# A change to a kernel

A Trainium2 kernel in raw Bass. Each change is traced through the code before it is run; then its result is given, and at the end why.

## The inputs

The reference program's inputs, by name, type and shape:

~~~text
x: float32 [32, 64, 512]
ctx_1024: float32 [32, 1601, 512]
L0_xattn_w_sim: float32 [1536]
L0_xattn_b_sim: float32 [1]
L0_xattn_W_qv: float32 [2048, 512]
L0_xattn_b_qv: float32 [512]
L0_attn_decay: float32 [512]
L0_attn_Wr: float32 [512, 512]
L0_attn_br: float32 [512]
L0_attn_Wg: float32 [512, 512]
L0_attn_bg: float32 [512]
L0_attn_Wo: float32 [512, 512]
L0_attn_bo: float32 [512]
L0_attn_ln_w: float32 [512]
L0_attn_ln_b: float32 [512]
L0_ffn_gate_w: float32 [8, 512]
L0_ffn_gate_up_proj: float32 [8, 512, 1024]
L0_ffn_down_proj: float32 [8, 512, 512]
~~~

## The kernel

This version passes the check below. Parts that the changes do not touch are left out, as marked.

~~~python
from contextlib import ExitStack
import concourse.bass as bass
from concourse import mybir
F32 = mybir.dt.float32
F32R = mybir.dt.float32r
BF16 = mybir.dt.bfloat16
I32 = mybir.dt.int32
U32 = mybir.dt.uint32
ALU = mybir.AluOpType
ACT = mybir.ActivationFunctionType
AX = mybir.AxisListType
P = 128
# ... lines 13 to 15 left out
        self.B, self.L, self.D = x.shape
# ... lines 17 to 19 left out
        self.C = self.D // P
        self.PAIRS = self.N // P
# ... lines 22 to 35 left out
Q = 32
# ... lines 37 to 48 left out
def turn(bank, name, p, step):
    if step == "first":
        return FIRST_TURNS[bank].index(name)
    order = LAST_TURNS if step == "last" else FULL_TURNS
    return len(FIRST_TURNS[bank]) + p * len(FULL_TURNS[bank]) + order[bank].index(name)
def before(p):
# ... lines 55 to 61 stand in the diff
    sems = []
    with ExitStack() as stack:
        def sb(name, shape, dt=F32):
            return stack.enter_context(nc.sbuf_tensor(name, shape, dt))
        def sem(name):
            sems.append(nc.alloc_semaphore(name=name))
            return sems[-1]
        ctx_two = [[x2[:, b * TWO:(b + 1) * TWO, :] for b in range(2)], [sb(f"ctx_two{b}", [P, TWO, D]) for b in range(2)]]
        ctx_one = [sb(f"ctx_one{b}", [P, ONE, D]) for b in range(2)]
        qr = x2[:, 2 * TWO:2 * TWO + C, :].rearrange("p c (e i) -> p (c e) i", e=QUADS)
# ... lines 72 to 76 left out
        xb = [sb(f"xb{s}", [P, D]) for s in range(2)]
# ... lines 78 to 112 left out
        T = [stack.enter_context(nc.psum_tensor(f"T{s}", [P, 512], F32)) for s in range(2)]
        O = stack.enter_context(nc.psum_tensor("O", [P, 512], F32))
        Y = stack.enter_context(nc.psum_tensor("Y", [P, 512], F32))
# ... lines 116 to 121 left out
        ctx_one_in = [sem(f"ctx_one_in{i}") for i in range(len(PARTS_ONE))]
# ... lines 123 to 129 stand in the diff
        rstd_ready, nr_ready = sem("rstd_ready"), sem("nr_ready")
# ... lines 131 to 154 left out
        x1_ready = sem("x1_ready")
        def first(p):
            return isinstance(p, int) and p == 0
# ... lines 158 to 176 left out
        def _(sp):
# ... lines 178 to 192 left out
            with nc.allow_non_contiguous_dma(reason="two small weight vectors, a column for each block of 32"):
                for a in range(QUADS):
                    rows = slice(a * Q, (a + 1) * Q)
# ... lines 196 to 211 left out
            def step(p, s, load, store):
                nxt = p + 1 if isinstance(p, int) else sp.snap(p + 1)
                if load:
                    after = p + 2 if isinstance(p, int) else sp.snap(p + 2)
                if store:
                    prev = p - 1 if isinstance(p, int) else sp.snap(p - 1)
                    sp.wait_ge(x1_ready, p)
                    sp.dma_start(x1[prev], xb[1 - s][:]).then_inc(x1_out, 16)
# ... lines 220 to 229 left out
            with sp.Fori(0, (PAIRS - 4) // 2) as i:
                step(2 * i + 1, 1, True, True)
                step(2 * i + 2, 0, True, True)
            step(PAIRS - 3, 1, True, True)
            step(PAIRS - 2, 0, False, True)
            sp.wait_ge(av_done, PAIRS - 1)
            sp.wait_ge(x1_out, 16 * (PAIRS - 2))
            ahead.load(sp)
# ... lines 238 to 245 stand in the diff
                pool.memset(ctx_one[b][64:96, ONE - 1, :], 0.0).then_inc(tail_zero, 1)
# ... lines 247 to 263 left out
            def body(p, s, step, loads):
                f = p + 1
                if step == "full":
                    if first(p):
                        pool.wait_ge(wqv_in, 32)
                    own_weights(p, 0)
                    own_weights(p, 1)
                if step != "last":
                    if later(f, 2):
                        pool.wait_ge(x1_out, 16 * (f - 1))
                    pool.wait_ge(x_in, 16 * (f + 1))
                    pool.tensor_tensor(xb[1 - s if step != "first" else 0][:], x_sb[:], bqv_b[:], ALU.add).then_inc(xb_ready, 1)
                if step == "full":
                    own_weights(p, 2)
                    own_weights(p, 3)
                if loads is not None:
                    power(f + 1)
# ... lines 281 to 284 left out
        def _(pe):
# ... lines 286 to 292 left out
            def turn_probs(q, p, step):
# ... lines 294 to 297 left out
                for i in range(n):
                    pos = AV_ORDER[n0 + i]
                    rows = tile_rows(pos)
# ... lines 301 to 308 left out
            def spread_queries(f, fs):
                pe.wait_ge(hcT_ready, f + 1)
                for e in range(QUADS):
                    rows = slice(e * Q, (e + 1) * Q)
# ... lines 313 to 333 left out
            def values(p, s, step):
                pe.wait_ge(hqh_ready, p)
                for n, pos in enumerate(AV_ORDER):
# ... lines 337 to 345 left out
                    for b in range(2):
                        rows = tile_rows(pos)
                        src, i = context(s, b, pos)
# ... lines 349 to 406 left out
        def _(act):
            copy = nc.scalar.copy
# ... lines 409 to 421 left out
            def queries(f, e):
                act.wait_ge(q_full, QUADS * f + e + 1)
                for c in range(C):
                    k = c * QUADS + e
                    act.activation(qr[:, k, :], S[:, e, c * P:(c + 1) * P], ACT.Identity,
                                   scale=w3R[:, k:k + 1], bias=w2R[:, k:k + 1]).then_inc(q_ready, 1)
            def body(p, s, step, loads):
# ... lines 429 to 464 left out
                if front:
# ... lines 466 to 470 left out
                    def exp(i, a0, a1, pos, n, w):
                        act.activation(probs4[:, a0:a1, pos:pos + n, 0:w], S4[:, a0:a1, pos:pos + n, 0:w], ACT.Exp, bias=nmx[:, 0:1],
                                       accum_out=z4[:, i:i + 1]).then_inc(exp_done, 1)
# ... lines 474 to 478 left out
                    drain_probs(act, copy, 1, p, step)
                    drain_probs(act, copy, 2, p, step)
                    drain_probs(act, copy, 3, p, step)
                if loads is not None:
                    tokens(f + 1, s if back else 1)
            for e in range(QUADS):
                rows = slice(e * Q, (e + 1) * Q)
                act.copy(spread[rows, :].rearrange("p (a s) -> p a s", a=QUADS),
                         ident[rows, None, rows].to_broadcast([Q, QUADS, Q])).then_inc(spread_ready, 1)
# ... lines 488 to 491 left out
        def _(dve):
            copy = nc.vector.tensor_copy
            dve.wait_ge(const_in, 176)
            def norm_stats(f):
# ... lines 496 to 500 left out
                dve.bn_aggr(mv[:], stats[:]).then_inc(stat_done, 1)
# ... lines 502 to 510 stand in the diff
                if loads is not None:
                    dve.wait_ge(ctx_two_in[fs], 32 * loads)
# ... lines 513 to 534 left out
            def body(p, s, step, loads):
                front, back = step != "last", step != "first"
                f, fs = p + 1, (1 - s) if back else 0
                if front:
                    dve.wait_ge(hc_ready, f + 1)
                    dve.wait_ge(tcol_ready, f)
                    dve.tensor_tensor_reduce(out=f3[:].rearrange("p c i -> p (c i)"), in0=tok_rows[:], in1=w1_b[:], scale=1.0, scalar=0.0,
                                             op0=ALU.mult, op1=ALU.add, accum_out=s1[:]).then_inc(s1_ready, 1)
# ... lines 543 to 592 left out
                if front:
# ... lines 594 to 596 left out
                    if loads is not None:
                        turn_ahead(f + 1, s if back else 1, loads, (0,))
                    drain_probs(dve, copy, 0, p, step)
# ... lines 600 to 603 left out
                    dve.reciprocal(rz[:], zsum[:]).then_inc(rz_ready, 1)
# ... lines 605 to 611 stand in the diff
                dve.tensor_tensor(f3[:], hcT[s][:], T[0][:].rearrange("p (c i) -> p c i", c=C),
# ... lines 613 to 618 left out
def make_identity(nc, ident):
    with nc.semaphore("ident_zero") as ident_zero, nc.Block() as block:
        @block.gpsimd
        def _(pool):
            pool.memset(ident[:], 0.0).then_inc(ident_zero, 1)
# ... lines 624 to 626 left out
class RecurrenceWeights:
    def __init__(self, nc, sh, Wr, Wo, decay, ln_w, ln_b, bo, gate_w, stack):
        def sb(name, shape):
            return stack.enter_context(nc.sbuf_tensor(name, shape, F32))
        self.Wr, self.Wo = (sb(n, [P, sh.C, sh.D]) for n in ("wr_rows", "wo_rows"))
        self.ln_w, self.ln_b, self.bo = (sb(n, [P, sh.D]) for n in ("lnw_b", "lnb_b", "bo_b"))
        self.gate_w = sb("gw", [sh.E, sh.D])
        self.decay = sb("dec_h", [P, P])
        self.transfers = [(rows[:], src.rearrange("(k p) d -> p k d", p=P)) for rows, src in ((self.Wr, Wr), (self.Wo, Wo))]
        self.transfers += [(rows[:], bcast_row(src)) for rows, src in ((self.ln_w, ln_w), (self.ln_b, ln_b), (self.bo, bo))]
        self.transfers += [(self.gate_w[:], gate_w)]
        self.transfers += [(self.decay[c * sh.B:(c + 1) * sh.B, :],
# ... lines 639 to 652 stand in the diff
class GatesAhead:
    def __init__(self, nc, sh, x1, Wg, x2, stack):
        self.tiles = 8
        self.wg_rows = x2[:, self.tiles:self.tiles + sh.C, :]
        self.x_in, self.w_in = (stack.enter_context(nc.semaphore(n)) for n in ("gates_x_in", "gates_w_in"))
        self.transfers = [(self.wg_rows, Wg.rearrange("(k p) d -> p k d", p=P), self.w_in),
                          (x2[:, 0:self.tiles, :], x1[0:self.tiles].rearrange("k p d -> p k d"), self.x_in)]
# ... lines 660 to 666 stand in the diff
        def sb(name, shape, dt=F32):
            return stack.enter_context(nc.sbuf_tensor(name, shape, dt))
        def sem(name):
            return stack.enter_context(nc.semaphore(name))
        wg_rows = ahead.wg_rows
# ... lines 672 to 676 left out
        xt = rt.x2
# ... lines 678 to 683 left out
        u, cc = rw.u, rw.c
# ... lines 685 to 687 left out
        mhalf = sb("g_mhalf", [P, 1])
# ... lines 689 to 694 stand in the diff
        uc_out = rw.uc_out
# ... lines 696 to 704 left out
        xnH_ready, xnL_ready = sem("g_xnH_ready"), sem("g_xnL_ready")
# ... lines 706 to 711 left out
        wr_permuted, wr_full, wr_ready = sem("wr_permuted"), sem("wr_full"), sem("wr_ready")
        block = stack.enter_context(nc.Block())
        u_rows = u_d.rearrange("(c b) l e -> (b l) c e", c=C)
        c_rows = c_d.rearrange("(c b) l e -> (b l) c e", c=C)
        @block.sync
        def _(sp):
# ... lines 718 to 724 stand in the diff
            def store(k, s):
                base = bass.ds(k * P, P) if isinstance(k, int) else bass.ds(sp.snap(k * P), P)
# ... lines 727 to 729 left out
                sp.dma_start(c_rows[base], cc[s][:].rearrange("p (c e) -> p c e", c=C)).then_inc(uc_out[s], 16)
# ... lines 731 to 736 stand in the diff
            pool.wait_ge(half_set, 1)
# ... lines 738 to 777 left out
        def _(pe):
            pe.wait_ge(ahead.w_in, 16)
# ... lines 780 to 784 left out
            def turn(k, s):
                pe.wait_ge(xn_ready, k + 1)
                if later(k, 2):
                    pe.wait_ge(xnL_ready, k - 1)
                for c in range(C):
                    last = pe.transpose(T[s][:, c * P:(c + 1) * P], xn[s][:, c * P:(c + 1) * P], ident[:])
                last.then_inc(xT_full, 1)
            def gates(k, s):
                pe.wait_ge(xnL_ready, k + 1)
                if later(k, 2):
                    pe.wait_ge(zt_ready, k - 1)
                for c in range(C):
                    pe.matmul(Z[s][:], xnH[s][:, c, :], wgH[:, c, :], start=(c == 0), stop=False)
                    pe.matmul(Z[s][:], xnH[s][:, c, :], wgL[:, c, :], start=False, stop=False)
                    last = pe.matmul(Z[s][:], xnL[s][:, c, :], wgH[:, c, :], start=False, stop=(c == C - 1))
                last.then_inc(z_full, 1)
# ... lines 801 to 820 stand in the diff
                act.wait_ge(wT_full, k + 1)
                act.copy(wgH[:, :, k * P:(k + 1) * P], WT[k][:].rearrange("p (c e) -> p c e", c=C)).then_inc(wH_ready, 1)
            def norm(k, s):
                tile = xt[:, k if isinstance(k, int) else act.snap(k), :]
                act.wait_ge(ahead.x_in, 16)
# ... lines 826 to 829 left out
                act.activation(xn[s][:], tile, ACT.Identity, scale=rstd[s][:, 0:1], bias=nr[s][:, 0:1]).then_inc(xn_ready, 1)
            def drain(k, s):
# ... lines 832 to 834 left out
                act.copy(xnH[s][:], T[s][:].rearrange("p (c i) -> p c i", c=C)).then_inc(xnH_ready, 1)
# ... lines 836 to 840 left out
            def step(k, s):
# ... lines 842 to 845 left out
                if not (isinstance(k, int) and k + 2 >= TILES):
# ... lines 847 to 850 left out
            act.wait_ge(row_in, 48)
# ... lines 852 to 866 stand in the diff
                dve.wait_ge(om_done, 1)
                dve.tensor_scalar(om_b[:], om_b[:], -1.0, 1.0, ALU.mult, ALU.add).then_inc(om_done, 1)
                dve.wait_ge(om_done, 2)
            def statistics(k, s):
                tile = xt[:, k if isinstance(k, int) else dve.snap(k), :]
                dve.wait_ge(ahead.x_in, 16)
                if later(k, MID):
                    dve.wait_ge(x_mid, 16)
                    dve.wait_ge(x_end, 16)
# ... lines 876 to 890 left out
            def low_x(k, s):
# ... lines 892 to 894 left out
                dve.tensor_tensor(xnL[s][:], T[s][:].rearrange("p (c i) -> p c i", c=C), xnH[s][:].bitcast(F32),
                                  ALU.subtract).then_inc(xnL_ready, 1)
# ... lines 897 to 901 left out
            def u_product(k, s, stored):
                dve.wait_ge(z_ready, k + 1)
                if later(k, 2):
# ... lines 905 to 921 stand in the diff
                    statistics(k + 3, 1 - s)
# ... lines 923 to 932 left out
            with dve.Fori(2, TILES // 2 - 2) as i:
                step(2 * i, 0, i - 1)
                step(2 * i + 1, 1, i - 1)
            for k in range(TILES - 4, TILES):
# ... lines 937 to 944 stand in the diff
        self.tiles = (2 * sh.N + sh.E * (P - 1)) // P
        self.spare = self.tiles - 2 * sh.N // P
        self.rows = sh.E * self.region + self.spare * P
        tiles, E = sh.N // P, sh.E
        def sb(name, shape, dt=F32):
            return stack.enter_context(nc.sbuf_tensor(name, shape, dt))
        self.x2 = x2
# ... lines 952 to 961 left out
def recurrence(nc, sh, ident, x1, u_d, c_d, rw, rt, ex):
    D, C, E, B = sh.D, sh.C, sh.E, sh.B
    TILES, ST = sh.N // P, P // B
# ... lines 965 to 967 left out
    with ExitStack() as stack:
        def sb(name, shape, dt=F32):
            return stack.enter_context(nc.sbuf_tensor(name, shape, dt))
        def sem(name):
            return stack.enter_context(nc.semaphore(name))
# ... lines 973 to 981 stand in the diff
        df_h = sb("df_h", [P, P])
# ... lines 983 to 987 left out
        ut = [sb(f"ut{s}", [P, ST, P]) for s in range(2)]
        ct = [sb(f"ct{s}", [P, ST, P]) for s in range(2)]
# ... lines 990 to 1005 left out
        ahead, equal = sb("ahead", [P, E, E]), sb("equal", [P, E, E])
# ... lines 1007 to 1018 left out
        more = sb("more", [P, E, TILES])
# ... lines 1020 to 1030 left out
        Wb = [psum(f"Wb{s}") for s in range(2)]
        zero_set, zero_out = sem("zero_set"), sem("zero_out")
# ... lines 1033 to 1041 stand in the diff
        wo_done, xp_ready, x2_ready = sem("wo_done"), sem("xp_ready"), sem("x2_ready")
        st3_done, ln3_ready, rs3_ready = sem("st3_done"), sem("ln3_ready"), sem("rs3_ready")
# ... lines 1044 to 1048 left out
        block = stack.enter_context(nc.Block())
        x1_tiles = x1.rearrange("k p d -> (k p) d").rearrange("(b k t) d -> k t b d", t=ST, k=TILES)
        def first(k):
            return isinstance(k, int) and k == 0
        def k1(k):
            return isinstance(k, int) and k == 1
        def has(j):
            return not isinstance(j, int) or 0 <= j < TILES
        def walk(eng, body):
            for k in range(TILES):
# ... lines 1059 to 1078 stand in the diff
            AHEAD = TILES - 2
            first_unwritten = sh.N // P
            unwritten = [range(first_unwritten + i, rt.tiles, AHEAD) for i in range(AHEAD)]
# ... lines 1082 to 1108 stand in the diff
            pool.memset(mhalf[:], -0.5).then_inc(consts, 1)
            pool.memset(zero[:], 0.0).then_inc(zero_set, 1)
# ... lines 1111 to 1147 left out
            def add_bo(j, s, half, loads):
                cols = slice(half * D // 2, (half + 1) * D // 2)
                if half == 0:
                    pool.wait_ge(x_in[s], 16 * loads)
                if first(j):
                    pool.wait_ge(bo_ready, 1)
                pool.tensor_tensor(xt[s][:, cols], xt[s][:, cols], bo_b[:, cols], ALU.add).then_inc(xp_ready, 1)
            def body(k, n, scan, loads):
                s = n % 2
                bo_loads = (k + 1) // 2 if isinstance(k, int) else loads - 1 + s
                if not scan:
                    if has(k - 1):
                        power2(k - 1, 1 - s)
                        for half in range(2):
                            add_bo(k - 1, 1 - s, half, bo_loads)
                    if has(k - 2):
                        power3(k - 2)
                    pool.wait_ge(places_ready, k - 4)
                    for which in range(2):
                        scatter(k - 5, (n - 5) % RING, which)
                    return
                for st in range(ST):
                    if not (st == 0 and first(k)):
# ... lines 1171 to 1177 stand in the diff
                        pool.wait_ge(gd_done, t)
                        pool.tensor_tensor(g[:], gd[:], ct[s][:, st, :], ALU.add).then_inc(g_ready, 1)
                    half = st - 2 if k == 1 else st
                    if 0 <= half < 2 and has(k - 1):
                        add_bo(k - 1, 1 - s, half, bo_loads)
                    if st == 2 and has(k - 1):
                        power2(k - 1, 1 - s)
                    if st == 3 and has(k - 2):
                        power3(k - 2)
                    if st in (1, 2) and has(k - 5):
                        pool.wait_ge(pred_full, ST * k + st)
                        scatter(k - 5, (n - 5) % RING, st - 1)
# ... lines 1190 to 1193 left out
        def _(pe):
            def turn_weight(n):
                pe.wait_ge(w_permuted, n + 1)
                if n >= 2:
                    pe.wait_ge(wo_ready, n - 1)
                for c in range(C):
                    last = pe.transpose((Yb, XT)[n % 2][:, c * P:(c + 1) * P], w_perm[n % 2][:, c, :], ident[:])
                last.then_inc(wo_full, 1)
            def bo_product(c):
                pe.wait_ge(bo_step, c + 1)
                pe.matmul(Bo[:, c * P:(c + 1) * P], bo_col[:, c:c + 1].to_broadcast([P, P]), ident[:],
                          start=True, stop=True).then_inc(bo_full, 1)
            def turn_router():
                pe.wait_ge(rw.loaded, rw.all_loaded)
# ... lines 1208 to 1210 left out
            def predict(k, s, st):
                pe.wait_ge(yT_ready, ST * k + st)
                src, prev = (yT[s], st - 1) if st else (yT[1 - s], ST - 1)
# ... lines 1214 to 1261 left out
            def body(k, n, scan, loads):
                s = n % 2
                for st in range(ST):
                    if scan and not (st == 0 and first(k)):
                        predict(k, s, st)
                    if first(k) and st == 2 or k1(k) and st == 0:
                        turn_weight(2 if first(k) else 3)
                        bo_product(2 if first(k) else 3)
                    if k1(k) and st == 1:
                        turn_router()
                    if has(k - 1):
                        if st == 0 and not scan:
                            pe.wait_ge(yT_ready, ST * k)
                        for c in ((), (0,), (1,), (2, 3))[st] if k1(k) else (st,):
                            wo_chunk(k - 1, 1 - s, c)
                        if st == 0:
                            turn_y(k - 1, 1 - s)
                    if st == 1 and has(k - 3):
                        turn_xn3(k - 3, (n - 3) % RING)
                    if has(k - 3) and scan and st >= 2:
                        logits(k - 3, (2 * st - 4, 2 * st - 3))
                    if has(k - 3) and not scan and st == 2:
                        logits(k - 3, range(C))
                    if st == 3 and has(k - 4):
                        prefix(k - 4)
# ... lines 1287 to 1293 left out
        def _(act):
            act.wait_ge(rw.loaded, rw.all_loaded)
            act.activation(df_h[:], dec_h[:], ACT.Sigmoid).then_inc(df_ready, 1)
            def take_wo(k):
                act.wait_ge(wo_full, k + 1)
                act.copy(WoT[:, :, k * P:(k + 1) * P],
                         (Yb, XT)[k % 2][:].rearrange("p (c e) -> p c e", c=C)).then_inc(wo_ready, 1)
            def take_router():
                act.wait_ge(router_full, 1)
                act.copy(gwT[:], Lg[:, 0:C * E].rearrange("p (c e) -> p c e", c=C)).then_inc(gwT_ready, 1)
            def take_xn3(j):
# ... lines 1305 to 1307 left out
                act.copy(xn3T[:], XT[:].rearrange("p (c i) -> p c i", c=C)).then_inc(xn3T_ready, 1)
# ... lines 1309 to 1312 left out
            def norm3(k, n, loads):
                tile = rt.x2[:, idx(act, k - 2), :]
                act.wait_ge(rs3_ready, 2 * (k - 1))
                if has(k - 6):
                    act.wait_ge(x_scattered[n % 2], scattered(k, loads))
                act.activation(xn3[(n - 2) % RING][:], tile, ACT.Identity, scale=rs3[:, 0:1], bias=nr3[:, 0:1]).then_inc(xn3_ready, 1)
            def body(k, n, scan, loads):
                if first(k):
                    for c in range(2, C):
                        take_wo(c)
                if k1(k):
                    take_router()
                if has(k - 3):
                    take_xn3(k - 3)
                if scan and has(k - 3):
                    exp(k - 3)
                if has(k - 2):
# ... lines 1330 to 1335 stand in the diff
            walk(act, body)
# ... lines 1337 to 1364 stand in the diff
                dve.drain()
                dve.bn_aggr(mv[:], st[:]).then_inc(done, 1)
# ... lines 1367 to 1375 left out
            def residual(j, s):
# ... lines 1377 to 1380 left out
                dve.scalar_tensor_tensor(tile, Wb[s][:], rs2[s][:, 0:1], xt[s][:], ALU.mult, ALU.add).then_inc(x2_ready, 1)
            def stats3(j):
                tile = rt.x2[:, idx(dve, j), :]
                dve.wait_ge(bo_ready, 1)
# ... lines 1385 to 1393 left out
            def compare_experts(j):
# ... lines 1395 to 1401 left out
                dve.tensor_tensor(ahead[:], other, this, ALU.is_gt).then_inc(top_step, 1)
# ... lines 1403 to 1405 left out
                dve.tensor_tensor(ahead[:], ahead[:], equal[:], ALU.add).then_inc(top_step, 1)
            def rank_experts(j):
# ... lines 1408 to 1410 left out
                dve.tensor_reduce(rank, ahead[:], axis=AX.X, op=ALU.add).then_inc(top_step, 1)
# ... lines 1412 to 1415 left out
            def row_places(k, n, loads):
# ... lines 1417 to 1428 left out
                if has(k - 6):
                    dve.wait_ge(x_scattered[n % 2], scattered(k, loads))
# ... lines 1431 to 1438 stand in the diff
                    dve.wait_ge(pred_full, t)
                    dve.tensor_tensor(m[:], Pb[:, 0:P], ut[s][:, st, :], ALU.mult).then_inc(m_done, 1)
                    dve.wait_ge(m_done, t)
                    dve.wait_ge(g_ready, t)
                    dve.tensor_tensor(H[:], g[:], m[:], ALU.subtract).then_inc(h_ready, 1)
                dve.wait_ge(h_ready, t + 1)
                dve.transpose(yT[s][:, :, st, :], H[:]).then_inc(yT_ready, 1)
            def body(k, n, scan, loads):
                s = n % 2
                if scan:
# ... lines 1449 to 1455 stand in the diff
                    compare_experts(k - 4)
# ... lines 1457 to 1463 stand in the diff
                    stats2(k - 1)
                if scan and has(k - 4):
                    rank_experts(k - 4)
                if scan:
# ... lines 1468 to 1474 stand in the diff
                    compare_experts(k - 4)
                    rank_experts(k - 4)
# ... lines 1477 to 1483 stand in the diff
                    row_places(k, n, loads)
# ... lines 1485 to 1536 left out
def experts(nc, sh, ident, ex, rt, out):
    D, C, E, F, SLOTS, PARTS = sh.D, sh.C, sh.E, ex.F, ex.SLOTS, ex.PARTS
    TOKEN_TILES, ST = sh.N // P, P // sh.B
# ... lines 1540 to 1542 left out
    TILES = rt.tiles
    assert TILES % 2 == 1
    with ExitStack() as stack:
        def sb(name, shape, dt=F32):
            return stack.enter_context(nc.sbuf_tensor(name, shape, dt))
        def sem(name):
            return stack.enter_context(nc.semaphore(name))
        def psum(name):
            return stack.enter_context(nc.psum_tensor(name, [P, 512], F32))
        xt = [sb(f"f_xt{s}", [P, D]) for s in range(2)]
# ... lines 1553 to 1574 left out
        g_full, sg_ready, u_full, h_ready = sem("f_g_full"), sem("sg_ready"), sem("f_u_full"), sem("f_h_ready")
# ... lines 1576 to 1593 left out
        def _(sp):
# ... lines 1595 to 1598 left out
            def store(t, s):
                rows = bass.ds(t * P if isinstance(t, int) else sp.snap(t * P), P)
                sp.wait_ge(y_ready, t + 1)
                sp.dma_start(rt.y_rows[rows, :], yt[s][:]).then_inc(y_out[s], 16)
            def body(t, s, more):
                if more:
                    sp.wait_ge(x_full, t + 1)
                    load(t + 2, s)
                if later(t, 1):
                    store(t - 1, 1 - s)
# ... lines 1609 to 1621 left out
        def _(pool):
# ... lines 1623 to 1644 left out
            for i in range(2):
# ... lines 1646 to 1654 left out
                def add(k):
                    n = i * FIRSTS + k
                    yk, x2 = y[i * TOKEN_TILES + k], rt.x2[:, k, :]
# ... lines 1658 to 1707 left out
            def body(t, s, n):
                slot = entry(pe, rt.slot_i, t, 0, SLOTS - 1)
                parts = entry(pe, rt.part_i, t, 0, PARTS * (E - 1))
                pe.wait_ge(xL_ready, t + 1)
                pe.wait_ge(w_parts, pe.snap(parts + GATE + 1))
                if later(t, 1):
                    pe.wait_ge(sg_ready, t)
                product(G, xH[s], xL[s], slot, GATE).then_inc(g_full, 1)
                if later(t, 1):
                    turn_h(t - 1)
                if not later(t, 1):
                    turn_x(t + 1, 1 - s, n)
                pe.wait_ge(w_parts, pe.snap(parts + UP + 1))
                product(U, xH[s], xL[s], slot, UP).then_inc(u_full, 1)
                if later(t, 1) and n is not None:
                    turn_x(t + 1, 1 - s, n)
                if later(t, 1):
                    down(t - 1)
# ... lines 1726 to 1746 left out
            def body(t, s, more):
                act.wait_ge(g_full, t + 1)
                act.wait_ge(h_ready, t)
                act.activation(sg[:], G[:], ACT.Silu).then_inc(sg_ready, 1)
                if later(t, 1):
                    take_h(t - 1)
                if more:
                    take_x(t + 1, 1 - s)
# ... lines 1755 to 1770 left out
        def _(dve):
# ... lines 1772 to 1797 left out
            def body(t, s, stored, more):
                if later(t, 1):
                    low_h(t - 1)
                else:
                    low_x(t + 1, 1 - s)
                gate(t)
                if later(t, 1) and more:
                    low_x(t + 1, 1 - s)
                if later(t, 1):
                    take_y(t - 1, 1 - s, stored)
# ... lines 1808 to 1885 left out
            def first(k):
                x2 = rt.x2[:, k, :]
                dve.scalar_tensor_tensor(x2, y[k], weight[0][:, k:k + 1], x2, ALU.mult, ALU.add).then_inc(first_added, 1)
            def second(k):
                x2 = rt.x2[:, k, :]
# ... lines 1891 to 1894 left out
                dve.scalar_tensor_tensor(x2, y[TOKEN_TILES + k], weight[1][:, k:k + 1], x2, ALU.mult, ALU.add).then_inc(dve_added, 1)
# ... lines 1896 to 1899 left out
def program(nc, x, ctx, w_sim, b_sim, W_qv, b_qv, decay, Wr, br, Wg, bg, Wo, bo, ln_w, ln_b, gate_w, gate_up, down, out):
    sh = Shapes(x, ctx, gate_w)
    C = sh.C
    x1 = nc.dram_tensor("x1", (sh.PAIRS, P, sh.D), F32, kind="Internal").ap()
    u_d = nc.dram_tensor("u", (C * sh.B, sh.L, P), F32, kind="Internal").ap()
    c_d = nc.dram_tensor("c", (C * sh.B, sh.L, P), F32, kind="Internal").ap()
    with ExitStack() as stack:
        ident = stack.enter_context(nc.sbuf_tensor("ident", [P, P], F32))
# ... lines 1908 to 1920 stand in the diff
        "L0_attn_decay", "L0_attn_Wr", "L0_attn_br", "L0_attn_Wg", "L0_attn_bg", "L0_attn_Wo", "L0_attn_bo",
# ... lines 1922 to 1936 left out
~~~

## The check

Each version is built for the chip and then run in the instruction-level simulator with its race detector on. The run must end, and the outputs must be finite and agree with the reference within bounds. A version can fail by a data race, a semaphore race, a deadlock, NaN or inf, wrong values, a read of memory that it has not written, or a refusal by the build. The simulator fills memory that was never written with NaN and refuses most reads of bytes that still belong to an earlier tile.

## Change 1, to the kernel above

~~~diff
--- before.py
+++ after.py
@@ -55,7 +55,7 @@
     return p - 1, "first" if isinstance(p, int) and p == 0 else "full"
 def later(p, n):
     return not isinstance(p, int) or p >= n
-def cross_attention(nc, sh, ident, x, ctx, w_sim, b_sim, W_qv, b_qv, x1, x2, ahead):
+def cross_attention(nc, sh, ident, x, ctx, w_sim, b_sim, W_qv, b_qv, x1, x1_out, x2, ahead):
     D, C, JT, JMAIN, JTAIL, PAIRS = sh.D, sh.C, sh.JT, sh.JMAIN, sh.JTAIL, sh.PAIRS
     ONE = JT - TWO
     DB = D // Q
@@ -123,7 +123,6 @@
         tail_zero = sem("tail_zero")
         turned = sem("turned")
         av_one = sem("av_one")
-        x1_out = sem("x1_out")
         consts = sem("consts")
         stat_done = sem("stat_done")
         ln_ready = sem("ln_ready")
@@ -238,8 +237,8 @@
             sp.wait_ge(x1_ready, PAIRS - 1)
             sp.dma_start(x1[PAIRS - 2], xb[0][:]).then_inc(x1_out, 16)
             sp.wait_ge(x1_ready, PAIRS)
-            sp.dma_start(x1[PAIRS - 1], xb[1][:]).then_inc(x1_out, 16)
-            sp.wait_ge(x1_out, 16 * PAIRS)
+            sp.dma_start(x1[PAIRS - 1], x2[:, PAIRS - 1, :]).then_inc(x1_out, 16)
+            sp.wait_ge(x1_out, 16 * (PAIRS - 1))
         @block.gpsimd
         def _(pool):
             for b in range(2):
@@ -502,9 +501,10 @@
                 dve.wait_ge(stat_done, f + 1)
                 dve.tensor_scalar(ve[:], mv[:, 1:2], LN_EPS, None, ALU.add).then_inc(ln_ready, 1)
                 dve.tensor_scalar(nmean[:], mv[:, 0:1], -1.0, None, ALU.mult).then_inc(ln_ready, 1)
-            def add_x(p, s):
+            def add_x(p, s, step):
+                rows = x2[:, PAIRS - 1, :] if step == "last" else xb[s][:]
                 dve.wait_ge(y_done, p + 1)
-                dve.tensor_tensor(xb[s][:], Y[:], xb[s][:], ALU.add).then_inc(x1_ready, 1)
+                dve.tensor_tensor(rows, Y[:], xb[s][:], ALU.add).then_inc(x1_ready, 1)
             def turn_tiles(pos, n, src, i, b):
                 return dve.transpose(ctxT[:, pos:pos + n, b], src[:, i:i + n, :].rearrange("p t (k r) -> p t k r", r=Q))
             def turn_ahead(f, fs, loads, turns):
@@ -605,7 +605,7 @@
                     if loads is not None:
                         turn_ahead(f + 1, s if back else 1, None, (1, 2))
                 if back:
-                    add_x(p, s)
+                    add_x(p, s, step)
             def second_factor(p, s, step):
                 dve.wait_ge(hqT_ready, p + 1)
                 dve.wait_ge(hcb_done, p + 1)
@@ -639,14 +639,32 @@
                             decay[c * P:(c + 1) * P].rearrange("(o d) -> o d", o=1).to_broadcast([sh.B, P])) for c in range(sh.C)]
         self.WrT = sb("WrT", [P, sh.C, sh.D])
         self.w_perm = [sb(f"w_perm{i}", [P, sh.C, P]) for i in range(2)]
+        self.w_scaled = sb("w_scaled", [P, sh.D])
+        self.w_sum, self.w_nmean, self.bo_col = (sb(n, [P, sh.C]) for n in ("w_sum", "w_nmean", "bo_col"))
+        self.w_permuted, self.bo_step, self.wo_step, self.wo_full = (
+            stack.enter_context(nc.semaphore(n)) for n in ("w_permuted", "bo_step", "wo_step", "wo_full"))
         self.loaded = stack.enter_context(nc.semaphore("recurrence_w_in"))
         self.u, self.c = ([sb(f"g_{n}{s}", [P, sh.D]) for s in range(2)] for n in "uc")
         self.uc_out = [stack.enter_context(nc.semaphore(f"uc_out{s}")) for s in range(2)]
         self.all_out = 32 * (sh.N // P // 2)
         self.all_loaded = 16 * len(self.transfers)
-    def permuted(self, n, src):
-        r = self.decay.shape[0] // 4
-        return self.w_perm[n % 2][:].rearrange("p q (c r) -> p q c r", r=r), src.rearrange("p (c q r) -> p q c r", q=4, r=r)
+    def permuted(self, src):
+        return src.rearrange("p (c q r) -> p q c r", q=4, r=self.decay.shape[0] // 4)
+    def permuted_into(self, n):
+        return self.w_perm[n % 2][:].rearrange("p q (c r) -> p q c r", r=self.decay.shape[0] // 4)
+    def scale_bo(self, dve, k):
+        dve.tensor_tensor_reduce(out=self.w_scaled[:], in0=self.Wo[:, k], in1=self.ln_b[:], scale=1.0, scalar=0.0,
+                                 op0=ALU.mult, op1=ALU.add, accum_out=self.bo_col[:, k:k + 1]).then_inc(self.bo_step, 1)
+    def scale_wo(self, dve, k):
+        dve.wait_ge(self.bo_step, k + 1)
+        dve.tensor_tensor_reduce(out=self.w_scaled[:], in0=self.Wo[:, k], in1=self.ln_w[:], scale=1.0, scalar=0.0,
+                                 op0=ALU.mult, op1=ALU.add, accum_out=self.w_sum[:, k:k + 1]).then_inc(self.wo_step, 1)
+        dve.wait_ge(self.wo_step, 2 * k + 1)
+        dve.tensor_scalar(self.w_nmean[:, k:k + 1], self.w_sum[:, k:k + 1], -1.0 / self.ln_w.shape[1], None, ALU.mult).then_inc(self.wo_step, 1)
+        dve.wait_ge(self.wo_step, 2 * k + 2)
+        if k >= 2:
+            dve.wait_ge(self.wo_full, k - 1)
+        dve.tensor_scalar(self.permuted_into(k), self.permuted(self.w_scaled[:]), self.w_nmean[:, k:k + 1], None, ALU.add).then_inc(self.w_permuted, 1)
     def load(self, eng):
         for dst, src in self.transfers:
             eng.dma_start(dst, src).then_inc(self.loaded, 16)
@@ -660,7 +678,7 @@
     def load(self, eng):
         for dst, src, done in self.transfers:
             eng.dma_start(dst, src).then_inc(done, 16)
-def recurrence_gates(nc, sh, ident, x1, bg, br, decay, u_d, c_d, rw, rt, ahead):
+def recurrence_gates(nc, sh, ident, x1, x1_out, bg, br, decay, u_d, c_d, rw, rt, ahead):
     D, C, N = sh.D, sh.C, sh.N
     TILES = N // P
     with ExitStack() as stack:
@@ -689,6 +707,7 @@
         T = [stack.enter_context(nc.psum_tensor(f"g_T{s}", [P, 512], F32)) for s in range(2)]
         Z = [stack.enter_context(nc.psum_tensor(f"g_Z{s}", [P, 512], F32)) for s in range(2)]
         WT = T + Z
+        WR = [stack.enter_context(nc.psum_tensor(f"g_W{n}", [P, 512], F32)) for n in range(C)]
         row_in = sem("g_row_in")
         x_mid, x_end = sem("g_x_mid"), sem("g_x_end")
         MID, END = ahead.tiles, ahead.tiles + C
@@ -718,7 +737,7 @@
             sp.dma_start(bg_b[:], bcast_row(bg)).then_inc(row_in, 16)
             sp.dma_start(br_b[:], bcast_row(br)).then_inc(row_in, 16)
             sp.dma_start(dec_b[:], bcast_row(decay)).then_inc(row_in, 16)
-            sp.dma_start(xt[:, END:TILES, :], x1[END:TILES].rearrange("k p d -> p k d")).then_inc(x_end, 16)
+            sp.dma_start(xt[:, END:TILES - 1, :], x1[END:TILES - 1].rearrange("k p d -> p k d")).then_inc(x_end, 16)
             rw.load(sp)
             sp.wait_ge(wT_full, C)
             sp.dma_start(xt[:, MID:END, :], x1[MID:END].rearrange("k p d -> p k d")).then_inc(x_mid, 16)
@@ -731,6 +750,7 @@
             with sp.Fori(0, TILES // 2) as i:
                 store(2 * i, 0)
                 store(2 * i + 1, 1)
+            sp.wait_ge(x1_out, 16 * TILES)
         @block.gpsimd
         def _(pool):
             pool.memset(mhalf[:], -0.5).then_inc(half_set, 1)
@@ -801,20 +821,22 @@
             turn(0, 0)
             turn(1, 1)
             gates(0, 0)
-            with pe.Fori(0, TILES // 2 - 1) as i:
+            def turn_wr(n):
+                pe.wait_ge(wr_permuted, n + 1)
+                for q in range(C):
+                    last = pe.transpose(WR[n][:, q * P:(q + 1) * P], rw.w_perm[n % 2][:, q, :], ident[:])
+                last.then_inc(wr_full, 1)
+            with pe.Fori(0, TILES // 2 - 3) as i:
                 turn(2 * i + 2, 0)
                 gates(2 * i + 1, 1)
                 turn(2 * i + 3, 1)
                 gates(2 * i + 2, 0)
+            for n in range(C):
+                k = TILES - C + n
+                turn(k, k % 2)
+                gates(k - 1, (k - 1) % 2)
+                turn_wr(n)
             gates(TILES - 1, 1)
-            pe.wait_ge(xnL_ready, TILES)
-            for n in range(C):
-                pe.wait_ge(wr_permuted, n + 1)
-                if n >= 2:
-                    pe.wait_ge(wr_ready, n - 1)
-                for c in range(C):
-                    last = pe.transpose(T[n % 2][:, c * P:(c + 1) * P], rw.w_perm[n % 2][:, c, :], ident[:])
-                last.then_inc(wr_full, 1)
         @block.scalar
         def _(act):
             for k in range(C):
@@ -852,15 +874,26 @@
             act.activation(om_b[:], dec_b[:], ACT.Sigmoid).then_inc(om_done, 1)
             for k in range(4):
                 step(k, k % 2)
-            with act.Fori(2, TILES // 2 - 1) as i:
+            def permute_wr(n):
+                act.wait_ge(rw.loaded, rw.all_loaded)
+                if n >= 2:
+                    act.wait_ge(wr_full, n - 1)
+                act.copy(rw.permuted_into(n), rw.permuted(rw.Wr[:, n])).then_inc(wr_permuted, 1)
+            def take_wr(n):
+                act.wait_ge(wr_full, n + 1)
+                act.copy(rw.WrT[:, :, n * P:(n + 1) * P], WR[n][:].rearrange("p (c e) -> p c e", c=C)).then_inc(wr_ready, 1)
+            early = TILES - C - 2
+            with act.Fori(2, early // 2) as i:
                 step(2 * i, 0)
                 step(2 * i + 1, 1)
-            for k in (TILES - 2, TILES - 1):
+            for k in range(early, TILES):
                 step(k, k % 2)
+                if k - early < C:
+                    permute_wr(k - early)
+                if k - early >= 2:
+                    take_wr(k - early - 2)
             gate(TILES - 1, 1)
-            for n in range(C):
-                act.wait_ge(wr_full, n + 1)
-                act.copy(rw.WrT[:, :, n * P:(n + 1) * P], T[n % 2][:].rearrange("p (c e) -> p c e", c=C)).then_inc(wr_ready, 1)
+            act.wait_ge(wr_ready, C)
         @block.vector
         def _(dve):
             def one_minus_decay():
@@ -905,17 +938,9 @@
                     dve.wait_ge(c_ready, k - 1)
                     dve.wait_ge(uc_out[s], 32 * stored)
                 dve.tensor_tensor(u[s][:], z[s][:], om_b[:], ALU.mult).then_inc(u_ready, 1)
-            def permute_wr(n):
-                dve.wait_ge(rw.loaded, rw.all_loaded)
-                if n >= 2:
-                    dve.wait_ge(wr_full, n - 1)
-                dst, rows = rw.permuted(n, rw.Wr[:, n])
-                dve.tensor_copy(dst, rows).then_inc(wr_permuted, 1)
             def step(k, s, stored):
                 if later(k, 2):
                     u_product(k - 2, s, stored)
-                if isinstance(k, int) and k == TILES - 1:
-                    permute_wr(0)
                 if not (isinstance(k, int) and k + 1 >= TILES):
                     low_x(k + 1, 1 - s)
                 if not (isinstance(k, int) and k + 3 >= TILES):
@@ -937,8 +962,10 @@
                 step(k, k % 2, (k - 2) // 2)
             for k in (TILES - 2, TILES - 1):
                 u_product(k, k % 2, k // 2)
-                permute_wr(k - TILES + 3)
-            permute_wr(3)
+            dve.wait_ge(rw.loaded, rw.all_loaded)
+            dve.wait_ge(wr_full, C - 1)
+            rw.scale_bo(dve, 0)
+            rw.scale_wo(dve, 0)
 class Routing:
     def __init__(self, nc, sh, x2, stack):
         self.region = P + sh.N
@@ -973,9 +1000,7 @@
         def psum(name):
             return stack.enter_context(nc.psum_tensor(name, [P, 512], F32))
         w_perm, WrT = rw.w_perm, rw.WrT
-        w_scaled = sb("w_scaled", [P, D])
-        w_sum, w_nmean = sb("w_sum", [P, C]), sb("w_nmean", [P, C])
-        bo_col = sb("bo_col", [P, C])
+        bo_col = rw.bo_col
         gwT = sb("gwT", [P, C, E])
         xt = rw.c
         lnw_b, lnb_b, bo_b, gw, dec_h = rw.ln_w, rw.ln_b, rw.bo, rw.gate_w, rw.decay
@@ -1033,9 +1058,10 @@
         uc_in = [sem(f"uc_in{s}") for s in range(2)]
         x_in = [sem(f"r_x_in{s}") for s in range(2)]
         consts, df_ready = sem("r_consts"), sem("df_ready")
-        w_permuted, router_full, gwT_ready = sem("w_permuted"), sem("router_full"), sem("gwT_ready")
-        bo_step, bo_full, bo_ready = sem("bo_step"), sem("bo_full"), sem("bo_ready")
-        wo_step, wo_full, wo_ready = sem("wo_step"), sem("wo_full"), sem("wo_ready")
+        w_permuted, bo_step, wo_full = rw.w_permuted, rw.bo_step, rw.wo_full
+        router_full, gwT_ready = sem("router_full"), sem("gwT_ready")
+        bo_full, bo_ready = sem("bo_full"), sem("bo_ready")
+        wo_ready, c_first = sem("wo_ready"), sem("c_first")
         pred_full, m_done, gd_done, g_ready = sem("pred_full"), sem("m_done"), sem("gd_done"), sem("g_ready")
         h_ready, yT_ready = sem("h_ready"), sem("yT_ready")
         y_full, st2_done, ln2_ready, rs2_ready = sem("y_full"), sem("st2_done"), sem("ln2_ready"), sem("rs2_ready")
@@ -1059,20 +1085,23 @@
                 body(k, k % RING, True, k // 2 + 1)
             for k in range(TILES, TILES + LAG):
                 body(k, k % RING, False, None)
+        def uc_loaded(s, loads):
+            return 32 * loads - (16 if s == 0 else 0)
         def scattered(k, loads):
             return 32 * ((k - 4) // 2 if isinstance(k, int) else loads - 3)
         def idx(eng, k):
             return k if isinstance(k, int) else eng.snap(k)
+        def load_uc(eng, k, s):
+            steps = bass.ds(k * ST, ST)
+            eng.dma_start(ut[s][:], u_d[:, steps, :]).then_inc(uc_in[s], 16)
+            eng.dma_start(ct[s][:], c_d[:, steps, :]).then_inc(uc_in[s], 16)
         @block.sync
         def _(sp):
-            def load_uc(k, s):
-                steps = bass.ds(k * ST, ST) if isinstance(k, int) else bass.ds(sp.snap(k * ST), ST)
-                sp.dma_start(ut[s][:], u_d[:, steps, :]).then_inc(uc_in[s], 16)
-                sp.dma_start(ct[s][:], c_d[:, steps, :]).then_inc(uc_in[s], 16)
             for s in range(2):
                 sp.wait_ge(rw.uc_out[s], rw.all_out)
-            load_uc(0, 0)
-            load_uc(1, 1)
+            sp.dma_start(ct[0][:], c_d[:, 0:ST, :]).then_inc(c_first, 16)
+            sp.dma_start(ut[0][:], u_d[:, 0:ST, :]).then_inc(uc_in[0], 16)
+            load_uc(sp, 1, 1)
             def load_x(k, s):
                 sp.dma_start(xt[s][:], x1_tiles[k]).then_inc(x_in[s], 16)
             pads = [e * rt.region for e in range(E)] + [E * rt.region + i * P for i in range(rt.spare)]
@@ -1082,27 +1111,25 @@
             def load_ahead(k):
                 if k == 0:
                     sp.wait_ge(zero_set, 1)
+                else:
+                    sp.wait_ge(h_ready, ST * k)
                 for r in pads[k::AHEAD]:
                     sp.dma_start(rt.x_rows[r:r + P, :], zero[:]).then_inc(zero_out, 16)
                 for t in unwritten[k]:
                     sp.dma_start(rt.y_rows[t * P:(t + 1) * P, :], zero[:]).then_inc(zero_out, 16)
                 if 0 < k <= ex.SLOTS * ex.PARTS:
                     ex.load(sp, (k - 1) // ex.PARTS, (k - 1) % ex.PARTS)
-            def body(k, s, more):
-                nxt = k + 2 if isinstance(k, int) else sp.snap(k + 2)
+            def body(k, s):
                 cur = idx(sp, k)
                 if later(k, 2):
                     sp.wait_ge(x2_ready, k - 1)
                 load_x(cur, s)
-                if more:
-                    sp.wait_ge(h_ready, ST * k + ST)
-                    load_uc(nxt, s)
             assert ex.SLOTS * ex.PARTS < AHEAD
             for k in range(AHEAD):
-                body(k, k % 2, True)
+                body(k, k % 2)
                 load_ahead(k)
             for k in range(TILES - 2, TILES):
-                body(k, k % 2, False)
+                body(k, k % 2)
             sp.wait_ge(zero_out, 16 * (len(pads) + sum(len(u) for u in unwritten)))
         @block.gpsimd
         def _(pool):
@@ -1171,7 +1198,7 @@
                         t = ST * k + st
                         pool.wait_ge(h_ready, t)
                         if st == 0:
-                            pool.wait_ge(uc_in[s], 32 * loads)
+                            pool.wait_ge(uc_in[s], uc_loaded(s, loads))
                         if st == 1 and has(k - 5):
                             pool.wait_ge(places_ready, k - 4)
                         pool.tensor_tensor(gd[:], H[:], df_h[:], ALU.mult).then_inc(gd_done, 1)
@@ -1330,6 +1357,9 @@
                     norm3(k, n, loads)
                 if not scan and has(k - 3):
                     exp(k - 3)
+                if k + 2 < TILES:
+                    act.wait_ge(h_ready, ST * k + ST)
+                    load_uc(act, k + 2, n % 2)
             for c in range(2):
                 take_wo(c)
             act.wait_ge(df_ready, 1)
@@ -1337,28 +1367,12 @@
             act.activation(nmx_silu[:], mhalf[:], ACT.Silu)
         @block.vector
         def _(dve):
-            def scale_bo(k):
-                dve.tensor_tensor_reduce(out=w_scaled[:], in0=rw.Wo[:, k], in1=lnb_b[:], scale=1.0, scalar=0.0,
-                                         op0=ALU.mult, op1=ALU.add, accum_out=bo_col[:, k:k + 1]).then_inc(bo_step, 1)
-            def scale_wo(k):
-                dve.wait_ge(bo_step, k + 1)
-                dve.tensor_tensor_reduce(out=w_scaled[:], in0=rw.Wo[:, k], in1=lnw_b[:], scale=1.0, scalar=0.0,
-                                         op0=ALU.mult, op1=ALU.add, accum_out=w_sum[:, k:k + 1]).then_inc(wo_step, 1)
-                dve.wait_ge(wo_step, 2 * k + 1)
-                dve.tensor_scalar(w_nmean[:, k:k + 1], w_sum[:, k:k + 1], -1.0 / D, None, ALU.mult).then_inc(wo_step, 1)
-                dve.wait_ge(wo_step, 2 * k + 2)
-                if k >= 2:
-                    dve.wait_ge(wo_full, k - 1)
-                dst, src = rw.permuted(k, w_scaled[:])
-                dve.tensor_scalar(dst, src, w_nmean[:, k:k + 1], None, ALU.add).then_inc(w_permuted, 1)
             def add_lnb():
                 dve.wait_ge(bo_full, C)
                 dve.tensor_tensor(bo_b[:], bo_b[:], Bo[:], ALU.add).then_inc(bo_ready, 1)
-            for k in range(2):
-                if k:
-                    dve.wait_ge(w_permuted, k)
-                scale_bo(k)
-                scale_wo(k)
+            dve.wait_ge(w_permuted, 1)
+            rw.scale_bo(dve, 1)
+            rw.scale_wo(dve, 1)
             dve.wait_ge(consts, 6 + 2 * E)
             def norm_stats(src, st, mv, ve, nm, done, ready, j):
                 dve.bn_stats(st[:], src)
@@ -1431,8 +1445,10 @@
                 dve.tensor_copy(pl_i[n % 2][:], plf[:]).then_inc(places_ready, 1)
             def scan_step(k, s, st, loads):
                 t = ST * k + st
-                if st == 0:
-                    dve.wait_ge(uc_in[s], 32 * loads)
+                if first(k):
+                    dve.wait_ge(*((uc_in[s], uc_loaded(s, loads)) if st else (c_first, 16)))
+                elif st == 0:
+                    dve.wait_ge(uc_in[s], uc_loaded(s, loads))
                 if st == 0 and first(k):
                     dve.tensor_copy(H[:], ct[s][:, st, :]).then_inc(h_ready, 1)
                 else:
@@ -1449,7 +1465,7 @@
                     scan_step(k, s, 0, loads)
                 if first(k):
                     dve.wait_ge(w_permuted, 2)
-                    scale_bo(2)
+                    rw.scale_bo(dve, 2)
                 if has(k - 2):
                     residual(k - 2, s)
                 if scan and has(k - 4):
@@ -1457,7 +1473,7 @@
                 if scan:
                     scan_step(k, s, 1, loads)
                 if first(k):
-                    scale_wo(2)
+                    rw.scale_wo(dve, 2)
                 if k1(k):
                     add_lnb()
                 if has(k - 1):
@@ -1468,7 +1484,7 @@
                     scan_step(k, s, 2, loads)
                 if first(k):
                     dve.wait_ge(w_permuted, 3)
-                    scale_bo(3)
+                    rw.scale_bo(dve, 3)
                 if has(k - 2):
                     stats3(k - 2)
                 if not scan and has(k - 4):
@@ -1477,7 +1493,7 @@
                 if scan:
                     scan_step(k, s, 3, loads)
                 if first(k):
-                    scale_wo(3)
+                    rw.scale_wo(dve, 3)
                 if has(k - 3):
                     top_logit(k - 3)
                 if has(k - 4):
@@ -1908,13 +1924,14 @@
         make_identity(nc, ident)
         x2 = stack.enter_context(nc.sbuf_tensor("x2", [P, sh.N // P, sh.D], F32))
         ahead = GatesAhead(nc, sh, x1, Wg, x2, stack)
+        x1_out = stack.enter_context(nc.semaphore("x1_out"))
         cross_attention(nc, sh, ident, x.rearrange("(p b) l d -> p (b l) d", b=2), ctx.rearrange("(p b) j d -> p b j d", b=2),
-                        w_sim, b_sim, W_qv, b_qv, x1, x2, ahead)
+                        w_sim, b_sim, W_qv, b_qv, x1, x1_out, x2, ahead)
         rt = Routing(nc, sh, x2, stack)
         ex = Experts(nc, sh, gate_up, down, stack)
         with ExitStack() as inner:
             rw = RecurrenceWeights(nc, sh, Wr, Wo, decay, ln_w, ln_b, bo, gate_w, inner)
-            recurrence_gates(nc, sh, ident, x1, bg, br, decay, u_d, c_d, rw, rt, ahead)
+            recurrence_gates(nc, sh, ident, x1, x1_out, bg, br, decay, u_d, c_d, rw, rt, ahead)
             recurrence(nc, sh, ident, x1, u_d, c_d, rw, rt, ex)
         experts(nc, sh, ident, ex, rt, out)
 _INS = ["x", "ctx_1024", "L0_xattn_w_sim", "L0_xattn_b_sim", "L0_xattn_W_qv", "L0_xattn_b_qv",
~~~

### Trace

1. Hunks in order.
   - `cross_attention` takes `x1_out` from outside.
   - The local `x1_out` goes.
   - The last x1 store reads `x2[:, PAIRS - 1, :]`, and the closing wait falls from `16 * PAIRS` to `16 * (PAIRS - 1)`.
   - `add_x` writes that x2 row when `step == "last"`, and its call passes `step`.
   - `RecurrenceWeights` gains `w_scaled`, `w_sum`, `w_nmean`, `bo_col`, four semaphores, `scale_bo`, `scale_wo`, and a split `permuted`.
   - Gates: signature; four PSUM tensors `WR`; the `x_end` load stops at `TILES - 1`; a late wait `x1_out >= 16 * TILES`; PE interleaves `turn_wr`; ACT takes over `permute_wr` and interleaves `take_wr`; DVE loses `permute_wr` and runs weight 0 of `scale_bo`/`scale_wo`.
   - Recurrence: names alias `rw`; `c_first`, `uc_loaded`; `load_uc` moves to ACT; SP gains `h_ready` waits; Pool and DVE use the new counts; DVE starts at weight 1.
   - `program` allocates `x1_out`.

2. Gates PSUM. T takes 2 tensors, Z 2, WR 4, each [P, 512] fp32, one 2 KiB bank. That is 8 of 8 banks. No other PSUM allocation is printed in gates. WR no longer shares T, so the removed `pe.wait_ge(wr_ready, n - 1)` and the removed T-reuse waits have no bank left to protect. Closed.

3. Can the ACT/PE interleave lock? Write TILES as K and take C = 4; `early = K - 6`. ACT runs step K-6 then permute 0, step K-5 then permute 1, step K-4, permute 2 (waits `wr_full >= 1`), take 0. PE runs turn(K-4), gates(K-5), then `turn_wr(0)`, needing `wr_permuted >= 1`, supplied after step K-6. Permute 2 follows step K-4 and needs only this turn. Permute 3 waits `wr_full >= 2`, from `turn_wr(1)`, whose input came two steps earlier. Takes 2 and 3 wait for 3 and 4, each following turn(K-2) and turn(K-1). PE's activation inputs are one or more ACT steps ahead by `k + 2`; the step bodies are partly left out. No cycle appears in the printed waits.

4. Is `w_perm` overwritten early? `permute_wr(2)` writes slot 0 after `wr_full >= 1`; `permute_wr(3)` writes slot 1 after 2. DVE's `scale_wo(0)` writes slot 0 after `dve.wait_ge(wr_full, C - 1)`, that is 3, so `turn_wr(2)` has read it. `scale_wo(1)` writes slot 1 in the next block, after ACT's last takes have seen `wr_full` 4. Closed. The increments sit on the last transpose of each group, and the Trainium skill's TensorE page has matmuls complete in program order.

5. Weight semaphores across blocks. In gates DVE makes `bo_step` 1, `wo_step` 1 and 2, `w_permuted` 1. In recurrence it waits `w_permuted >= 1`, and `scale_wo(1)` waits `bo_step >= 2`, `wo_step >= 3` and 4. The counts continue on one `rw` object. `w_sum` and `w_nmean` columns are each written before their reads, with waits between. `rw.loaded` is waited at `all_loaded` before `Wo`, `ln_b`, `ln_w` are read. Closed.

6. `c_first` counts. For k = 0, st = 0, DVE waits `c_first >= 16` and copies `ct[0]`. For st = 1, `uc_loaded(0, 1)` = 16, the single `ut[0]` load. Pool at k = 0, st = 1 has no uc wait, but it waits `h_ready >= 1`, which follows DVE's `c_first` wait. k = 2: `32 * 2 - 16` = 48 = 16 + 32. k = 1 on slot 1: 32. These agree.

7. Does ACT's `load_uc` overwrite live data or lock? ACT waits `h_ready >= ST * k + ST`. Every H of tile k follows its `m` (reads `ut`) and its `g` (reads `ct`), except the first H of tile 0, which copies `ct[0]` itself, so the slot is free. At k = 0 ACT first runs `take_wo(3)`, needing PE's `turn_weight(3)` in body 1, st 0. PE's `predict(1, ...)` there needs `yT_ready >= 4`, from tile 0, already loaded; `w_permuted` 4 comes from DVE's `scale_wo(3)` after tile 0's scan. Tile 1's data comes from SP. No dependence on tile 2. ACT is an HWDGE engine, so the DMA is legal there.

8. SP's new `h_ready >= ST * k` in `load_ahead(k)` asks only that earlier tiles be scanned. At k = 1 it is 4. SP has issued `load_x` for tile 1 before it. Closed.

9. The last x2 row. `add_x(PAIRS - 1)` writes `x2[:, PAIRS - 1, :]`; the store waits `x1_ready >= PAIRS`. Gates no longer loads that row from DRAM and reads it from SBUF. Whether context or `qr` reaches that row depends on TWO, in lines left out. The in-flight store only reads the row, and SP's `x1_out >= 16 * TILES` at the end of gates precedes recurrence's writes of it. Closed as far as printed.

10. The closing wait of `cross_attention`. In order: `wait_ge(x1_ready, PAIRS - 1)`; store of x1[PAIRS-2] `.then_inc(x1_out, 16)`; `wait_ge(x1_ready, PAIRS)`; store of x1[PAIRS-1] `.then_inc(x1_out, 16)`; `wait_ge(x1_out, 16 * (PAIRS - 1))`. By then PAIRS stores have been issued on this semaphore. The first PAIRS - 2 are known complete from `sp.wait_ge(x1_out, 16 * (PAIRS - 2))` before `ahead.load`. So the counter starts from 16·(PAIRS-2), and two DMAs of 16 may be in flight. The wait asks for 16 more.
    Can the later store supply some or all of those 16? `x1_ready` is DVE's increment in `add_x`; the printed last `add_x` has no wait on `x1_out`, and writes x2, not the xb slot under store. Nothing printed makes the second store follow the first's completion. The Trainium skill's DMA page says that completion is not FIFO per issuing engine, and that two DMAs sharing one semaphore let the later one's early completions fill an earlier one's count. So either store's increments can meet this wait.

11. Does the old code have this exposure? Its wait was `16 * PAIRS`, all stores issued, hence unambiguous. The change introduces the partial wait, and does the opposite in recurrence, where `c_first` splits one transfer from its neighbour.

12. Consequence. The wait was meant to certify x1[PAIRS-2]. Gates then issues `xt[:, END:TILES - 1, :] <- x1[END:TILES - 1]`, which includes tile TILES - 2 = PAIRS - 2. The full count is only waited after the gates stores, too late. So a DRAM read of that tile may also be unordered with its write. This is downstream of step 10's ambiguity.

13. Weighing. PSUM, weight permutation, `load_uc` and count changes close. The standing fault is the wait in step 10, which two different DMAs can satisfy; it is met before the dependent load. In timing the earlier store has most of a body to land, so values may well be right, but no wait orders it. The forecast is a semaphore race at the `x1_out` wait, with the race on x1[PAIRS-2] behind it.

Verdict before the run: it fails with a semaphore race (chance of passing: 24 in 100).

### Result

The version failed with a semaphore race.

~~~text
SemaphoreRace: SP (I-3054) waits for semaphore $103 x1_out >= 240, which can be met by SP (I-363) (incremented it to 240) and also by SP (I-365) (incremented it to 256): on hardware the wait may pass after either.
~~~

## Trying a fix

Step 10 found this fault. With `PAIRS` 16, the wait for 240 (I-3054) is `16 * (PAIRS - 1)`; I-363 and I-365 are the stores of `x1[PAIRS - 2]` and `x1[PAIRS - 1]`. The wait must precede the last store, which can then still overlap the gates.

~~~diff
--- before.py
+++ after.py
@@ -238,6 +238,6 @@
             sp.dma_start(x1[PAIRS - 2], xb[0][:]).then_inc(x1_out, 16)
             sp.wait_ge(x1_ready, PAIRS)
+            sp.wait_ge(x1_out, 16 * (PAIRS - 1))
             sp.dma_start(x1[PAIRS - 1], x2[:, PAIRS - 1, :]).then_inc(x1_out, 16)
-            sp.wait_ge(x1_out, 16 * (PAIRS - 1))
         @block.gpsimd
         def _(pool):
~~~

At the moved wait only `PAIRS - 1` stores have been issued, so 240 means all of them, and the last increment is ordered after the wait. The gates then read a finished `x1[PAIRS - 2]`; the last store is covered by `16 * TILES`. No count or space changes. The risk is a second fault that this one hid, such as another use of the last x2 row in left-out lines. The other new waits close, so a pass is likely. Chance of passing: 82 in 100.

The patched version passed the check.

The run confirms that the moved wait removes the ambiguity and that no second fault stood behind it in the check; the patched version was not run on a chip. The patch cures the fault. It gives up only the overlap of the last two x1 stores. "The wait must precede the last store" is too strong: a semaphore of its own for that store would also do.

## Why change 1 failed

The deciding rule is in the Trainium skill's DMA page: completion is not FIFO per issuing engine, and two DMAs in flight on one semaphore can fill each other's count. Before the change the wait asked for `16 * PAIRS`, the total of all the stores, so no part of it could be met by the wrong one.

A chip is exposed too: the wait may pass before `x1[PAIRS - 2]` has landed, and gates then loads that tile in `x1[END:TILES - 1]`. The report names only the semaphore race; a stale load of that tile was not observed.

The trace in hindsight. The forecast before the first run was right, and step 10 decided it. Steps 11 and 12 agree with the code. The patched version orders step 12's load of tile PAIRS - 2 after its store, since the wait now comes before the last store is issued. Steps 3 and 9 rested partly on left-out lines (the ACT step bodies, and whether context or `qr` reaches the last x2 row). The lines they doubted, and the weight and `c_first` counts, stand unchanged in the patched version, which passed the check.

To carry over. When a wait asks for less than the total of the DMA completions that may be in flight on its semaphore, check whether a DMA it does not mean to count can supply the count. Order that DMA's increment after the wait or after the increments that the wait counts, wait for the total, or give that transfer its own semaphore.
